# A change to a kernel

A Trainium2 kernel in raw Bass. Each change is traced through the code before it is run; then its result is given, and at the end why.

## The reference

~~~python
import numpy as np
import jax
import jax.numpy as jnp
def _softmax(x, axis=-1):
    return jax.nn.softmax(x, axis=axis)
def _gelu(x):
    return jax.nn.gelu(x, approximate=True)
def _silu(x):
    return jax.nn.silu(x)
def _sigmoid(x):
    return jax.nn.sigmoid(x)
def _layernorm(x, axis=-1, eps=1e-05):
    m = jnp.mean(x, axis=axis, keepdims=True)
    v = jnp.var(x, axis=axis, keepdims=True)
    return (x - m) / jnp.sqrt(v + eps)
def _scatter_add(tgt, idx, src, axis=0):
    return tgt.at[idx].add(src)
def _segment_sum(src, seg, n):
    return jax.ops.segment_sum(src, seg, n)
kernel_name = 'mk_rec_standalone_d1_rec_r8_b4fa67'
def setup_inputs(seed: int=0):
    np.random.seed(seed)
    _w = jnp.asarray
    def _rec_inputs():
        import jax
        import jax.numpy as jnp
        _rk = jax.random.key(seed)
        r_x = -9.29491e-05 + 1.00016 * jax.random.normal(jax.random.fold_in(_rk, 1), (2048, 39, 64), jnp.float32)
        return r_x
    r_x = _rec_inputs()
    def _L0_rec_setup():
        import jax, jax.numpy as jnp
        import numpy as np
        key = jax.random.key(seed)
        ks = jax.random.split(key, 4)
        B, F, D, A = (256, 39, 64, 64)
        x = jax.random.normal(ks[0], (B, F, D), dtype=jnp.float32)
        W_w = jax.random.normal(ks[1], (D, A), dtype=jnp.float32) * (1.0 / np.sqrt(D))
        b_w = jnp.zeros((A,), dtype=jnp.float32)
        W_h = jax.random.normal(ks[2], (A,), dtype=jnp.float32) * (1.0 / np.sqrt(A))
        b_h = jnp.zeros((1,), dtype=jnp.float32)
        W_p = jax.random.normal(ks[3], (D, 1), dtype=jnp.float32) * (1.0 / np.sqrt(D))
        b_p = jnp.zeros((1,), dtype=jnp.float32)
        return {'x': x, 'W_w': W_w, 'b_w': b_w, 'W_h': W_h, 'b_h': b_h, 'W_p': W_p, 'b_p': b_p}
    _L0_rec_all = _L0_rec_setup()
    _L0_rec_in = {k: v for k, v in _L0_rec_all.items() if k in ('W_w', 'b_w', 'W_h', 'b_h', 'W_p', 'b_p')}
    del _L0_rec_all
    return {'r_x': r_x, 'L0_rec_W_w': _L0_rec_in['W_w'], 'L0_rec_b_w': _L0_rec_in['b_w'], 'L0_rec_W_h': _L0_rec_in['W_h'], 'L0_rec_b_h': _L0_rec_in['b_h'], 'L0_rec_W_p': _L0_rec_in['W_p'], 'L0_rec_b_p': _L0_rec_in['b_p']}
def reference(r_x, L0_rec_W_w, L0_rec_b_w, L0_rec_W_h, L0_rec_b_h, L0_rec_W_p, L0_rec_b_p):
    import jax
    import jax.numpy as jnp
    def _L0_rec_ref(x, W_w, b_w, W_h, b_h, W_p, b_p):
        import jax, jax.numpy as jnp
        import numpy as np
        B, F, D = x.shape
        row, col = np.triu_indices(F, k=1)
        ip = x[:, row, :] * x[:, col, :]
        hidden = jax.nn.relu(jnp.einsum('bpd,da->bpa', ip, W_w) + b_w)
        logits = jnp.einsum('bpa,a->bp', hidden, W_h) + b_h[0]
        a = jax.nn.softmax(logits, axis=1)[:, :, None]
        pooled = jnp.sum(a * ip, axis=1)
        return pooled @ W_p + b_p
    y = _L0_rec_ref(r_x, L0_rec_W_w, L0_rec_b_w, L0_rec_W_h, L0_rec_b_h, L0_rec_W_p, L0_rec_b_p)
    return y
_drawn_inputs = setup_inputs
def setup_inputs(seed=0):
    import zlib
    import numpy as np
    out = dict(_drawn_inputs(seed))
    spreads = {'L0_rec_b_w': (0.0, 0.1)}
    factors = {}
    for name, (base, spread) in spreads.items():
        noise = np.random.default_rng([zlib.crc32(name.encode()), seed]).standard_normal(out[name].shape)
        drawn = base * np.exp(spread * noise) if base else spread * noise
        out[name] = jnp.asarray(drawn.astype(out[name].dtype))
    for name, factor in factors.items():
        out[name] = (out[name] * factor).astype(out[name].dtype)
    return out
~~~

## The kernel

This version passes the check below. Lines that stand in the diff are not repeated here, as marked.

~~~python
import concourse.bass as bass
from concourse import mybir
from contextlib import ExitStack
def bass_pairwise_attention_pooling(
    nc: bass.Bass,
    x: bass.AP,
    w_hidden: bass.AP,
    b_hidden: bass.AP,
    w_logit: bass.AP,
    b_logit: bass.AP,
    w_out: bass.AP,
    b_out: bass.AP,
    y: bass.AP,
):
    fp32 = mybir.dt.float32
    ALU = mybir.AluOpType
    ACT = mybir.ActivationFunctionType
    AX = mybir.AxisListType
    BATCHES, FIELDS, D = x.shape
    A = w_hidden.shape[1]
    P = 2 * D
    assert P == 128 and A == D and FIELDS % 2 == 1
    HALF = BATCHES // 2
    OFFSETS = FIELDS // 2
    PAIRS = FIELDS * OFFSETS
    WIDE = FIELDS + OFFSETS
    QUADS = 4
    STEPS = HALF // QUADS
    GROUP_STEPS = P // 2 // QUADS
    GROUPS = STEPS // GROUP_STEPS
    BLOCK_STEPS = 4
    BLOCKS = STEPS // BLOCK_STEPS
    GROUP_BLOCKS = GROUP_STEPS // BLOCK_STEPS
    ROW_DUOS = BLOCK_STEPS * QUADS // 2
    BLOCK_DUOS = 2 * ROW_DUOS
    ROWS = D + FIELDS
    TILE = 32
    LINE = 2 * TILE
# ... lines 39 to 77 stand in the diff
    gram = nc.dram_tensor("gram", [BATCHES, FIELDS, WIDE], fp32, kind="Internal").ap()
    gram_blocks = gram.rearrange("(v u p h) i w -> h u i v p w", h=2, v=BLOCKS, u=2)
    gram_rows = gram.rearrange("(t q h) i w -> h q t (i w)", h=2, q=QUADS)
    y_rows_dram = y.rearrange("(g c) o -> g (c o)", g=GROUPS)
    ctx = ExitStack()
    with ctx:
        def sb(name, shape, dt=fp32):
            return ctx.enter_context(nc.sbuf_tensor(name, shape, dt))
        def ps(name, shape):
            return ctx.enter_context(nc.psum_tensor(name, shape, fp32))
        def sem(name):
            return ctx.enter_context(nc.semaphore(name))
        w_tiles = sb("w_tiles", [P, P])
        b_col = sb("b_col", [P, 1])
        wp_col = sb("wp_col", [P, 1])
        bh_col = sb("bh_col", [P, 1])
        bp_col = sb("bp_col", [P, 1])
        head_cols = sb("head_cols", [P, 2, TILE + GROUP_STEPS - 1])
        head_w = sb("head_w", [P, BLOCK_STEPS, 2, TILE])
        ident = sb("ident", [P, P])
        first_x_rows = sb("first_x_rows", [ROWS, 2 * ROW_DUOS, D])
        x_rows = sb("x_rows", [P, BLOCK_DUOS, 2, TILE])
        x_wide = sb("x_wide", [P, BLOCK_DUOS, LINE])
        x_scaled = sb("x_scaled", [P, BLOCK_DUOS, FIELDS])
# ... lines 102 to 108 stand in the diff
        exps = sb("exps", [P, 2, HCOLS])
        weighted = sb("weighted", [P, 2 * HCOLS])
        exp_sum = sb("exp_sum", [P, 1])
        pooled = sb("pooled", [P, 1])
        inv_sum = sb("inv_sum", [P, 1])
        y_all = sb("y_all", [P, GROUPS])
        y_rows = sb("y_rows", [GROUPS, P])
        z = ps("z", [P, 3, 2, BANK])
# ... lines 117 to 122 stand in the diff
        wp_col_loaded = sem("wp_col_loaded")
        scalars_loaded = sem("scalars_loaded")
        head_w_ready = sem("head_w_ready")
        ident_ready = sem("ident_ready")
        first_x_loaded = [sem(f"first_x_loaded{i}") for i in range(3)]
        x_loaded = sem("x_loaded")
        x_cols_ready = sem("x_cols_ready")
        x_turned = sem("x_turned")
        x_spread = sem("x_spread")
# ... lines 132 to 138 stand in the diff
        z_ready = sem("z_ready")
# ... lines 140 to 145 stand in the diff
        exps_ready = sem("exps_ready")
        pooled_ready = sem("pooled_ready")
        inv_ready = sem("inv_ready")
        y_ready = sem("y_ready")
        y_turned = sem("y_turned")
        y_rows_ready = sem("y_rows_ready")
        y_stored = sem("y_stored")
        N_SCALARS = 2
        GRAM_DMAS = 8
        VALUE_DMAS = 2 * QUADS
        block = ctx.enter_context(nc.Block())
        @block.sync
        def _(sp):
            def load(v):
                if isinstance(v, int) and v == 1:
                    sp.wait_ge(x_rows_zeroed, 1)
                else:
                    sp.wait_ge(x_spread, v + 1)
                for h in range(2):
                    for e in range(2):
                        for j, (first, rows) in enumerate(PIECES):
                            at = h * D + e * TILE
                            sp.dma_start(x_rows[at:at + rows, :, j, :],
# ... lines 169 to 175 stand in the diff
                        rows = gram_blocks[h, u, :, bass.ds(v, 1), :, :]
                        sp.dma_start(rows[:, :, :, 0:FIELDS],
# ... lines 178 to 184 stand in the diff
                    for h in range(2):
                        at = 32 * q + GROUP_STEPS * h
# ... lines 187 to 194 stand in the diff
            for h in range(2):
                sp.dma_start(b_col[h * D:(h + 1) * D, :],
                             b_hidden.rearrange("(a o) -> a o", o=1)).then_inc(b_col_loaded, 16)
            for h in range(2):
                sp.dma_start(wp_col[h * D:(h + 1) * D, :], w_out).then_inc(wp_col_loaded, 16)
            sp.wait_ge(zeroed, 1)
            for h in range(2):
                for b in range(2):
                    at = GROUP_STEPS - 1 + GROUP_STEPS * (h ^ b)
                    sp.dma_start(head_cols[h * D:(h + 1) * D, b, at:at + 1],
                                 w_logit.rearrange("(a o) -> a o", o=1)).then_inc(head_cols_loaded, 16)
            for col, scalar in ((bh_col, b_logit), (bp_col, b_out)):
# ... lines 207 to 228 stand in the diff
        @block.gpsimd
        def _(pool):
            nc.gpsimd.memset(ident[:, :], 0.0).then_inc(ident_ready, 1)
            pool.wait_ge(ident_ready, 1)
            nc.gpsimd.affine_select(out=ident[:, :], in_=ident[:, :], compare_op=ALU.not_equal, fill=1.0, base=0,
                                    pattern=[[-1, P]], channel_multiplier=1).then_inc(ident_ready, 1)
            def place_heads(step):
                pool.wait_ge(logits_done, step - BLOCK_STEPS + 1)
# ... lines 237 to 247 stand in the diff
                nc.gpsimd.tensor_copy(head_w[:, step, :, :], head_cols[:, :, at:at + TILE]).then_inc(head_w_ready, 1)
            for step in range(BLOCK_STEPS, STEPS):
                place_heads(step)
# ... lines 251 to 263 stand in the diff
                nc.vector.tensor_copy(x_wide[:, :, FIELDS:WIDE], x_wide[:, :, 0:OFFSETS]).then_inc(x_spread, 1)
                nc.vector.tensor_scalar(x_scaled[:, :, :], x_wide[:, :, 0:FIELDS], wp_col[:, 0:1], None,
                                        ALU.mult).then_inc(x_scaled_ready, 1)
            def spread_first():
                dve.wait_ge(x_cols_ready, 1)
                cols = z[:, FIRST_X[0][2], 0, 0:QUADS * FIELDS].rearrange("p (q f) -> p q f", f=FIELDS)
                nc.vector.tensor_copy(x_wide[:, 0:QUADS, 0:FIELDS], cols).then_inc(x_spread, 1)
                nc.vector.tensor_copy(x_wide[:, 0:QUADS, FIELDS:WIDE], cols[:, :, 0:OFFSETS]).then_inc(x_spread, 1)
            def multiply(v, i, duos=slice(0, QUADS), ready=prod_ready):
                first, stride, count = QUADS * i + duos.start, duos.step or 1, len(range(QUADS)[duos])
                x0 = x_wide[:, first:first + 1, 0:FIELDS]
                one = bass.AP(x0.tensor, x0.offset, [x0.ap[0], [stride * LINE, count], [1, FIELDS], [0, OFFSETS]])
                x1 = x_wide[:, first:first + 1, 1:1 + FIELDS]
                other = bass.AP(x1.tensor, x1.offset, [x1.ap[0], [stride * LINE, count], [1, FIELDS], [1, OFFSETS]])
                p0 = prod[:, i, PAIRS * duos.start:PAIRS * duos.start + 1]
                out = bass.AP(p0.tensor, p0.offset, [p0.ap[0], [stride * PAIRS, count], [OFFSETS, FIELDS], [1, OFFSETS]])
                if i == 0:
                    dve.wait_ge(x_spread, v + 2)
                if not (isinstance(v, int) and v == 0):
                    dve.wait_ge(z_ready, ITEMS * (v - 1) + place(THIRDS * i + THIRDS - 1) + 1)
                elif i in (1, 2):
                    dve.wait_ge(act_spread, 2 * i)
                nc.vector.tensor_tensor(out, one, other, ALU.mult).then_inc(ready, 1)
            def find_max(g):
                if isinstance(g, int) and g == GROUPS - 1:
                    dve.wait_ge(logits_done, GROUP_STEPS * (g + 1))
                    found = logits[:, :, 0:HCOLS]
                else:
                    dve.wait_ge(logits_free, g + 2)
                    found = logits_copy[:, :, :]
                nc.vector.tensor_reduce(neg_max[:, :], found, AX.XY, ALU.max, negate=True).then_inc(max_ready, 1)
# ... lines 295 to 325 stand in the diff
            for i in range(1, BLOCK_STEPS):
                multiply(0, i)
# ... lines 328 to 342 stand in the diff
                                  ).then_inc(y_rows_ready, 1)
        @block.scalar
        def _(act):
            def spread_rest():
                for i, (u, batches, slot) in enumerate(FIRST_X[1:]):
                    first, end = batches.start // 2, batches.stop // 2
                    act.wait_ge(x_cols_ready, i + 2)
                    cols = z[:, slot, u, first * FIELDS:end * FIELDS].rearrange("p (q f) -> p q f", f=FIELDS)
                    wide = x_wide[:, ROW_DUOS * u + first:ROW_DUOS * u + end, :]
                    nc.scalar.copy(wide[:, :, 0:FIELDS], cols).then_inc(act_spread, 1)
                    nc.scalar.copy(wide[:, :, FIELDS:WIDE], cols[:, :, 0:OFFSETS]).then_inc(act_spread, 1)
            def rectify(v, j):
# ... lines 355 to 372 stand in the diff
            def exponentials(g, taken):
                act.wait_ge(bias_ready, g + 1)
                if not (isinstance(g, int) and g == 0):
                    act.wait_ge(pooled_ready, g)
# ... lines 377 to 395 stand in the diff
            block_work(2, 0, 1)
            block_work(3, 1, 1)
# ... lines 398 to 407 stand in the diff
            def transpose(slot, u, duos):
                rows = slice(u * D, u * D + FIELDS)
                for d in duos:
                    duo = first_x_rows[rows, 2 * d:2 * d + 2, :].rearrange("f h d -> f (h d)")
# ... lines 412 to 417 stand in the diff
                        for h in range(2):
                            row, col, duo = h * D, (h ^ u) * D, u * ROW_DUOS + d
                            last = nc.tensor.matmul(z[col:col + FIELDS, GRAM_SLOT, u, FIELDS * d:FIELDS * (d + 1)],
                                                    x_scaled[row:row + D, duo, :], x_wide[row:row + D, duo, 0:FIELDS],
                                                    start=True, stop=True, tile_position=(row, col))
                last.then_inc(z_ready, 1)
            def chunk(v, j):
                i, k = j // THIRDS, j % THIRDS
                for a in range(0, A, TILE):
# ... lines 427 to 433 stand in the diff
                last.then_inc(z_ready, 1)
            def hidden_layer(v, j):
                i, k = j // THIRDS, j % THIRDS
                if isinstance(v, int) and v == 0 and i == 0:
                    pe.wait_ge(first_prod_ready if k == 0 else prod_ready, 1)
                elif k == 0:
                    pe.wait_ge(prod_ready, BLOCK_STEPS * v + i + 1)
                before = reads_before(j, v)
                if before is not None:
# ... lines 443 to 469 stand in the diff
                        part, row, b = half ^ c, c * A, q // 2
                        first, cols = q % 2 * PAIRS + part * HCOLS, HCOLS - part
                        last = nc.tensor.matmul(logits[TILE * q:TILE * (q + 1), part, 0:cols],
                                                head_w[row:row + A, e, b, :],
                                                hidden[row:row + A, e, b, first:first + cols],
                                                start=False, stop=True, skip_group_check=True,
                                                tile_position=(row, TILE * q))
                return last
            def first_half(v, i):
                pe.wait_ge(head_w_ready, BLOCK_STEPS * v + i + 1)
                pe.wait_ge(z_read, ITEMS * v + place(THIRDS * i + THIRDS - 1) + 1)
                nc.tensor.sem_inc(z_claimed, 1)
                logit_half(i, i % 2).then_inc(half_done, 1)
            def second_half(v, i):
# ... lines 484 to 496 stand in the diff
                chunks(9)
                first_half(v, 1)
                chunks(10, 11)
                second_half(v, 1)
                chunks(0)
                first_half(v, 2)
                chunks(1)
                second_half(v, 2)
                if following:
                    cross_work(v + 1)
                chunks(3)
# ... lines 508 to 531 stand in the diff
_INS = ['r_x', 'L0_rec_W_w', 'L0_rec_b_w', 'L0_rec_W_h', 'L0_rec_b_h', 'L0_rec_W_p', 'L0_rec_b_p']
_OUTS = [((2048, 1), 'float32')]
def kernel(**inputs):
    import numpy as _np
    import concourse.bacc as _bacc
    from concourse import mybir as _mybir
    from concourse.bass_utils import run_bass_kernel_spmd as _run
    nc = _bacc.Bacc("TRN2", target_bir_lowering=False, num_devices=1)
    arrays, args = {}, []
    for name in _INS:
        a = _np.ascontiguousarray(inputs[name])
        arrays[f"in_{name}_dram"] = a
        args.append(nc.dram_tensor(f"in_{name}_dram", a.shape, _mybir.dt.from_np(a.dtype), kind="ExternalInput").ap())
    for i, (shape, dtype) in enumerate(_OUTS):
        dt = _mybir.dt.from_np(_np.dtype(dtype))
        args.append(nc.dram_tensor(f"out_{i}_dram", shape, dt, kind="ExternalOutput").ap())
    bass_pairwise_attention_pooling(nc, *args)
    r = _run(nc, [arrays], core_ids=[0])
    return r.results[0]["out_0_dram"]
~~~

## The check

Each version is built for the chip and then run in the instruction-level simulator with its race detector on. The run must end, and the outputs must be finite and agree with the reference within bounds. A version can fail by a data race, a semaphore race, a deadlock, NaN or inf, wrong values, a read of memory that it has not written, or a refusal by the build. The simulator fills memory that was never written with NaN and refuses most reads of bytes that still belong to an earlier tile.

## Change 1, to the kernel above

~~~diff
--- before.py
+++ after.py
@@ -39,39 +39,32 @@
     assert D == 2 * TILE and FIELDS >= TILE and WIDE <= LINE
     FIRST_FIELD = FIELDS - TILE
     PIECES = ((FIRST_FIELD, TILE), (0, FIRST_FIELD))
-    assert GROUP_BLOCKS == 4 and GROUPS % 2 == 0
+    assert GROUP_BLOCKS == 4
     BANK = 512
     HCOLS = (PAIRS + 1) // 2
     THIRDS = 3
     CHUNKS = THIRDS * BLOCK_STEPS
     ITEMS = CHUNKS + 1
-    CROSS_AT, FIRST_CROSS_AT = 2, 6
+    CROSS_AT = 2
     CHUNK = 2 * PAIRS // THIRDS
     XCOLS = ROW_DUOS * FIELDS
     LOWEST = -3.0e38
     assert XCOLS <= BANK and CHUNK <= BANK and CHUNK * THIRDS == 2 * PAIRS
-    def cross_at(v):
-        return FIRST_CROSS_AT if isinstance(v, int) and v == 0 else CROSS_AT
-    def place(item, v=1):
-        return cross_at(v) if item == "gram" else item + (item >= cross_at(v))
-    FIRST_SLOTS = (1, 0, 2, 1, 2, 0, 1, 2, 0, 1, 0, 2)
     SLOTS = (1, 0, 1, 0, 2, 0, 1, 2, 0, 1, 0, 2)
     GRAM_SLOT = 2
-    X_CHUNK = 2
-    HELD = 8
-    def slot_of(item, v=1):
-        if item == "gram":
-            return GRAM_SLOT
-        return (FIRST_SLOTS if isinstance(v, int) and v == 0 else SLOTS)[item]
+    HELD = 5
+    def place(item):
+        return CROSS_AT if item == "gram" else item + (item >= CROSS_AT)
+    def slot_of(item):
+        return GRAM_SLOT if item == "gram" else SLOTS[item]
     def reads_before(item, v):
-        everything = (*range(CHUNKS), "gram")
-        slot, at = slot_of(item, v), place(item, v)
-        same = [place(other, v) for other in everything if slot_of(other, v) == slot and place(other, v) < at]
+        others = [place(other) for other in (*range(CHUNKS), "gram") if slot_of(other) == slot_of(item)]
+        same = [at for at in others if at < place(item)]
         if same:
             return ITEMS * v + max(same) + 1
         if isinstance(v, int) and v == 0:
             return None
-        return ITEMS * (v - 1) + max(place(other) for other in everything if slot_of(other) == slot) + 1
+        return ITEMS * (v - 1) + max(others) + 1
     FIRST_X = ((0, slice(0, ROW_DUOS), 2), (0, slice(ROW_DUOS, 2 * ROW_DUOS), 0), (1, slice(0, 2 * ROW_DUOS), 2))
     first_x_dram = x.rearrange("(v u b) f d -> u f v b d", v=BLOCKS, u=2)
     x_rows_dram = x.rearrange("(v p h) f (e d) -> h e f v p d", v=BLOCKS, h=2, e=2)
@@ -102,7 +95,7 @@
         prod = sb("prod", [P, BLOCK_STEPS, QUADS * PAIRS])
         hidden = sb("hidden", [P, BLOCK_STEPS, 2, 2 * PAIRS])
         gram_out = sb("gram_out", [P, 2, 2, ROW_DUOS, FIELDS])
-        values = sb("values", [P, 2, 2 * HCOLS])
+        values = sb("values", [P, 2 * HCOLS])
         neg_max = sb("neg_max", [P, 1])
         exp_bias = sb("exp_bias", [P, 1])
         logits_copy = sb("logits_copy", [P, 2, HCOLS])
@@ -117,6 +110,7 @@
         logits = ps("logits", [P, 2, BANK])
         zeroed = sem("zeroed")
         x_rows_zeroed = sem("x_rows_zeroed")
+        z_cleared = sem("z_cleared")
         w_loaded = sem("w_loaded")
         head_cols_loaded = sem("head_cols_loaded")
         b_col_loaded = sem("b_col_loaded")
@@ -132,7 +126,7 @@
         act_spread = sem("act_spread")
         x_scaled_ready = sem("x_scaled_ready")
         gram_written = [sem(f"gram_written{i}") for i in range(2)]
-        values_loaded = [sem(f"values_loaded{i}") for i in range(2)]
+        values_loaded = sem("values_loaded")
         first_prod_ready = sem("first_prod_ready")
         prod_ready = sem("prod_ready")
         z_claimed = sem("z_claimed")
@@ -140,6 +134,7 @@
         z_read = sem("z_read")
         half_done = sem("half_done")
         logits_done = sem("logits_done")
+        logits_opened = sem("logits_opened")
         max_ready = sem("max_ready")
         bias_ready = sem("bias_ready")
         logits_free = sem("logits_free")
@@ -169,7 +164,7 @@
                                          x_rows_dram[h, e, first:first + rows, bass.ds(v, 1), :, :]
                                          ).then_inc(x_loaded, 16)
             def write_gram(v, slot):
-                sp.wait_ge(z_read, ITEMS * v + place("gram", v) + 1)
+                sp.wait_ge(z_read, ITEMS * v + place("gram") + 1)
                 for u in range(2):
                     for h in range(2):
                         at = (h ^ u) * D
@@ -178,7 +173,9 @@
                                      gram_out[at:at + FIELDS, slot, u, :, :]).then_inc(gram_written[slot], 16)
                         sp.dma_start(rows[:, :, :, FIELDS:WIDE],
                                      gram_out[at:at + FIELDS, slot, u, :, 0:OFFSETS]).then_inc(gram_written[slot], 16)
-            def load_values(g, slot):
+            def load_values(g):
+                if not (isinstance(g, int) and g == 0):
+                    sp.wait_ge(pooled_ready, g)
                 for written in gram_written:
                     sp.wait_ge(written, 16 * GRAM_DMAS * (GROUP_BLOCKS // 2) * (g + 1))
                 for q in range(QUADS):
@@ -187,8 +184,8 @@
                         first = gram_rows[h, q, bass.ds(GROUP_STEPS * g, GROUP_STEPS), 1:2]
                         bands = bass.AP(first.tensor, first.offset,
                                         [first.ap[0], [WIDE + 1, FIELDS], [1, OFFSETS]])
-                        sp.dma_start(values[at:at + GROUP_STEPS, slot, 0:PAIRS].rearrange(
-                            "p (i k) -> p i k", k=OFFSETS), bands).then_inc(values_loaded[slot], 16)
+                        sp.dma_start(values[at:at + GROUP_STEPS, 0:PAIRS].rearrange(
+                            "p (i k) -> p i k", k=OFFSETS), bands).then_inc(values_loaded, 16)
             for i, (u, batches, _) in enumerate(FIRST_X):
                 sp.dma_start(first_x_rows[u * D:u * D + FIELDS, batches, :],
                              first_x_dram[u, :, 0, batches, :]).then_inc(first_x_loaded[i], 16)
@@ -207,22 +204,17 @@
                 sp.dma_start(col[:, :],
                              scalar.rearrange("(a o) -> a o", o=1).broadcast_to((P, 1))).then_inc(scalars_loaded, 16)
             load(1)
-            def group(g, pairs, last=False):
+            def group(g, last=False):
                 for m in range(GROUP_BLOCKS):
                     v = GROUP_BLOCKS * g + m
-                    if m == GROUP_BLOCKS - 1 and not (isinstance(g, int) and g < 2):
-                        sp.wait_ge(pooled_ready, g - 1)
                     write_gram(v, m % 2)
                     if not (last and m >= GROUP_BLOCKS - 2):
                         load(v + 2)
-                load_values(g, pairs)
-            group(0, 0)
-            group(1, 1)
-            with sp.Fori(1, GROUPS // 2 - 1) as k:
-                group(2 * k, 0)
-                group(2 * k + 1, 1)
-            group(GROUPS - 2, 0)
-            group(GROUPS - 1, 1, last=True)
+                load_values(g)
+            group(0)
+            with sp.Fori(1, GROUPS - 1) as g:
+                group(g)
+            group(GROUPS - 1, last=True)
             sp.wait_ge(y_rows_ready, 1)
             sp.dma_start(y_rows_dram, y_rows[:, :]).then_inc(y_stored, 16)
             sp.wait_ge(y_stored, 16)
@@ -237,11 +229,6 @@
                 at = GROUP_STEPS - 1 - step % GROUP_STEPS
                 nc.gpsimd.tensor_copy(head_w[:, step % BLOCK_STEPS, :, :],
                                       head_cols[:, :, at:at + TILE]).then_inc(head_w_ready, 1)
-            pool.wait_ge(x_spread, 2)
-            pool.wait_ge(act_spread, 4)
-            pool.wait_ge(wp_col_loaded, 16 * 2)
-            nc.gpsimd.tensor_scalar(x_scaled[:, :, :], x_wide[:, :, 0:FIELDS], wp_col[:, 0:1], None,
-                                    ALU.mult).then_inc(x_scaled_ready, 1)
             pool.wait_ge(head_cols_loaded, 16 * 4)
             for step in range(BLOCK_STEPS):
                 at = GROUP_STEPS - 1 - step
@@ -251,13 +238,14 @@
         @block.vector
         def _(dve):
             nc.vector.memset(head_cols[:, :, :], 0.0).then_inc(zeroed, 1)
+            nc.vector.memset(z[TILE:D, GRAM_SLOT, 0, QUADS * FIELDS:XCOLS], 0.0).then_inc(z_cleared, 1)
             nc.vector.memset(x_rows[:, :, 1, :], 0.0).then_inc(x_rows_zeroed, 1)
-            nc.vector.memset(values[:, :, PAIRS:2 * HCOLS], 0.0)
+            nc.vector.memset(values[:, PAIRS:2 * HCOLS], 0.0)
             nc.vector.memset(logits[:, 1, PAIRS - HCOLS:HCOLS], LOWEST).then_inc(logits_free, 1)
             def spread(v):
                 dve.wait_ge(x_loaded, 16 * 4 * len(PIECES) * v)
                 dve.wait_ge(prod_ready, BLOCK_STEPS * v)
-                dve.wait_ge(z_ready, ITEMS * (v - 1) + place("gram", v - 1) + 1)
+                dve.wait_ge(z_ready, ITEMS * (v - 1) + place("gram") + 1)
                 nc.vector.transpose(x_wide[:, :, :].rearrange("p q f -> p (q f)"),
                                     x_rows[:, :, :, :].rearrange("p q j d -> p (q j d)")).then_inc(x_turned, 1)
                 dve.wait_ge(x_turned, v)
@@ -295,31 +283,33 @@
                 dve.wait_ge(max_ready, g + 1)
                 nc.vector.tensor_scalar(exp_bias[:, :], neg_max[:, :], bh_col[:, 0:1], bh_col[:, 0:1],
                                         ALU.subtract, ALU.add).then_inc(bias_ready, 1)
-            def pool_group(g, slot, loads):
+            def pool_group(g):
                 dve.wait_ge(exps_ready, g + 1)
-                dve.wait_ge(values_loaded[slot], 16 * VALUE_DMAS * loads)
+                dve.wait_ge(values_loaded, 16 * VALUE_DMAS * (g + 1))
                 nc.vector.tensor_tensor_reduce(out=weighted[:, :], in0=exps[:, :, :].rearrange("p b n -> p (b n)"),
-                                               in1=values[:, slot, :], scale=1.0, scalar=0.0,
+                                               in1=values[:, :], scale=1.0, scalar=0.0,
                                                op0=ALU.mult, op1=ALU.add, accum_out=pooled[:, :]).then_inc(pooled_ready, 1)
                 nc.vector.reciprocal(inv_sum[:, :], exp_sum[:, :]).then_inc(inv_ready, 1)
                 dve.wait_ge(pooled_ready, g + 1)
                 dve.wait_ge(inv_ready, g + 1)
                 nc.vector.tensor_scalar(y_all[:, bass.ds(g, 1)], pooled[:, :], inv_sum[:, 0:1], bp_col[:, 0:1],
                                         ALU.mult, ALU.add).then_inc(y_ready, 1)
-            def block_work(v, ended=None, more=True):
+            def block_work(v, to_max=None, to_pool=None, more=True):
                 multiply(v, 0)
-                if ended is not None:
-                    find_max(ended[0])
+                if to_max is not None:
+                    find_max(to_max)
                 multiply(v, 1)
                 multiply(v, 2)
-                if ended is not None:
-                    pool_group(*ended)
+                if to_pool is not None:
+                    pool_group(to_pool)
                 multiply(v, 3)
                 if more:
                     spread(v + 1)
-            def group(g, ended=None):
-                for m in range(1, GROUP_BLOCKS + 1):
-                    block_work(GROUP_BLOCKS * g + m, ended=ended if m == 1 else None)
+            def group(g):
+                block_work(GROUP_BLOCKS * g + 1, to_max=g - 1)
+                block_work(GROUP_BLOCKS * g + 2, to_pool=g - 1)
+                block_work(GROUP_BLOCKS * g + 3)
+                block_work(GROUP_BLOCKS * g + 4)
             spread_first()
             multiply(0, 0, slice(0, QUADS, 2), first_prod_ready)
             multiply(0, 0, slice(1, QUADS, 2))
@@ -328,15 +318,15 @@
             dve.wait_ge(wp_col_loaded, 16 * 2)
             spread(1)
             dve.wait_ge(scalars_loaded, 16 * N_SCALARS)
-            group(0)
-            with dve.Fori(0, (GROUPS - 2) // 2) as k:
-                group(2 * k + 1, (2 * k, 0, k + 1))
-                group(2 * k + 2, (2 * k + 1, 1, k + 1))
-            block_work(BLOCKS - 3, ended=(GROUPS - 2, 0, GROUPS // 2))
-            block_work(BLOCKS - 2)
+            for v in range(1, GROUP_BLOCKS + 1):
+                block_work(v)
+            with dve.Fori(1, GROUPS - 1) as g:
+                group(g)
+            block_work(BLOCKS - 3, to_max=GROUPS - 2)
+            block_work(BLOCKS - 2, to_pool=GROUPS - 2)
             block_work(BLOCKS - 1, more=False)
             find_max(GROUPS - 1)
-            pool_group(GROUPS - 1, 1, GROUPS // 2)
+            pool_group(GROUPS - 1)
             dve.wait_ge(y_turned, 1)
             nc.vector.tensor_copy(y_rows[:, :].rearrange("g (t e) -> g t e", t=GROUP_STEPS),
                                   z[0:GROUPS, 0, 0, 0:P].rearrange("g (e t) -> g t e", t=GROUP_STEPS)
@@ -355,18 +345,18 @@
                 i, k = j // THIRDS, j % THIRDS
                 if k == 0 and not (isinstance(v, int) and v == 0):
                     act.wait_ge(logits_done, BLOCK_STEPS * (v - 1) + i + 1)
-                act.wait_ge(z_ready, ITEMS * v + place(j, v) + 1)
-                nc.scalar.activation(hidden[:, i, :, CHUNK * k:CHUNK * (k + 1)], z[:, slot_of(j, v), :, 0:CHUNK],
+                act.wait_ge(z_ready, ITEMS * v + place(j) + 1)
+                nc.scalar.activation(hidden[:, i, :, CHUNK * k:CHUNK * (k + 1)], z[:, slot_of(j), :, 0:CHUNK],
                                      ACT.Relu, bias=b_col[:, 0:1]).then_inc(z_read, 1)
             def copy_gram(v, slot, writes):
-                act.wait_ge(z_ready, ITEMS * v + place("gram", v) + 1)
+                act.wait_ge(z_ready, ITEMS * v + place("gram") + 1)
                 if not (isinstance(writes, int) and writes == 0):
                     act.wait_ge(gram_written[slot], 16 * GRAM_DMAS * writes)
                 nc.scalar.copy(gram_out[0:ROWS, slot, :, :, :],
                                z[0:ROWS, GRAM_SLOT, :, 0:XCOLS].rearrange("p u (d f) -> p u d f", f=FIELDS)
                                ).then_inc(z_read, 1)
             def copy_logits(g):
-                act.wait_ge(logits_done, GROUP_STEPS * (g + 1))
+                act.wait_ge(logits_opened, g + 2)
                 if not (isinstance(g, int) and g == 0):
                     act.wait_ge(exps_ready, g)
                 nc.scalar.copy(logits_copy[:, :, :], logits[:, :, 0:HCOLS]).then_inc(logits_free, 1)
@@ -377,19 +367,23 @@
                     act.wait_ge(inv_ready, g)
                 nc.scalar.activation(exps[:, :, :], taken, ACT.Exp, bias=exp_bias[:, 0:1],
                                      accum_out=exp_sum[:, :]).then_inc(exps_ready, 1)
-            def block_work(v, slot, writes, ended=None):
+            def block_work(v, slot, writes, to_copy=None, to_exp=None):
                 for j in range(CHUNKS):
                     rectify(v, j)
-                    if j == cross_at(v) - 1:
+                    if j == CROSS_AT - 1:
                         copy_gram(v, slot, writes)
-                    if j == 4 and ended is not None:
-                        copy_logits(ended)
-                    if j == 10 and ended is not None:
-                        exponentials(ended, logits_copy[:, :, :])
+                    if j == 4 and to_copy is not None:
+                        copy_logits(to_copy)
+                    if j == 9 and to_exp is not None:
+                        exponentials(to_exp, logits_copy[:, :, :])
             for h in range(2):
                 for c in range(2):
                     act.dma_start(w_tiles[h * D:(h + 1) * D, c * A:(c + 1) * A], w_hidden).then_inc(w_loaded, 16)
             spread_rest()
+            act.wait_ge(x_spread, 2)
+            act.wait_ge(act_spread, 4)
+            act.wait_ge(wp_col_loaded, 16 * 2)
+            nc.scalar.mul(x_scaled[:, :, :], x_wide[:, :, 0:FIELDS], wp_col[:, 0:1]).then_inc(x_scaled_ready, 1)
             act.wait_ge(b_col_loaded, 16 * 2)
             block_work(0, 0, 0)
             block_work(1, 1, 0)
@@ -398,10 +392,11 @@
             with act.Fori(1, GROUPS - 1) as g:
                 for m in range(GROUP_BLOCKS):
                     block_work(GROUP_BLOCKS * g + m, m % 2, GROUP_BLOCKS // 2 * g + m // 2,
-                               ended=g - 1 if m == 0 else None)
+                               to_copy=g - 1 if m == 0 else None, to_exp=g - 1 if m == 1 else None)
             for m in range(GROUP_BLOCKS):
                 v = BLOCKS - GROUP_BLOCKS + m
-                block_work(v, m % 2, v // 2, ended=GROUPS - 2 if m == 0 else None)
+                block_work(v, m % 2, v // 2, to_copy=GROUPS - 2 if m == 0 else None,
+                           to_exp=GROUPS - 2 if m == 1 else None)
             exponentials(GROUPS - 1, logits[:, :, 0:HCOLS])
         @block.tensor
         def _(pe):
@@ -412,6 +407,9 @@
                     last = nc.tensor.matmul(z[:, slot, u, FIELDS * d:FIELDS * (d + 1)], duo, ident[rows, rows],
                                             is_transpose=True, start=True, stop=True, tile_position=(u * D, 0))
                 last.then_inc(x_cols_ready, 1)
+            def run_up(count):
+                for _ in range(count):
+                    nc.tensor.matmul(z[:, slot_of(0), 0, 0:P], ident[:, :], ident[:, :], start=True, stop=True)
             def gram_matrices(v):
                 for d in range(ROW_DUOS):
                     for u in range(2):
@@ -427,7 +425,7 @@
                     for b in range(2):
                         for h in range(2):
                             row, col, first = h * D, (h ^ b) * A + a, 2 * PAIRS * b + CHUNK * k
-                            last = nc.tensor.matmul(z[col:col + TILE, slot_of(j, v), b, 0:CHUNK],
+                            last = nc.tensor.matmul(z[col:col + TILE, slot_of(j), b, 0:CHUNK],
                                                     w_tiles[row:row + D, col:col + TILE],
                                                     prod[row:row + D, i, first:first + CHUNK],
                                                     start=True, stop=True, tile_position=(row, col))
@@ -443,27 +441,30 @@
                     pe.wait_ge(z_read, before)
                 elif j == 1:
                     pe.wait_ge(act_spread, 2)
-                elif j == X_CHUNK:
-                    pe.wait_ge(x_spread, 2)
-                    pe.wait_ge(act_spread, 4)
                 nc.tensor.sem_inc(z_claimed, 1)
                 chunk(v, j)
             def cross_work(v):
-                j = cross_at(v)
+                j = CROSS_AT
                 pe.wait_ge(x_scaled_ready, v + 1)
                 if j % THIRDS == 0:
                     pe.wait_ge(prod_ready, BLOCK_STEPS * v + j // THIRDS + 1)
-                for item in ("gram", j):
-                    pe.wait_ge(z_read, reads_before(item, v))
+                if isinstance(v, int) and v == 0:
+                    pe.wait_ge(x_spread, 2)
+                    pe.wait_ge(act_spread, 4)
+                else:
+                    pe.wait_ge(z_read, reads_before("gram", v))
+                pe.wait_ge(z_read, reads_before(j, v))
                 nc.tensor.sem_inc(z_claimed, 1)
                 gram_matrices(v)
                 chunk(v, j)
             def open_logits():
                 for b in range(2):
                     for q in range(QUADS):
-                        nc.tensor.matmul(logits[TILE * q:TILE * (q + 1), b, HCOLS + 1:HCOLS + 3],
-                                         w_tiles[b * D:(b + 1) * D, 0:TILE], w_tiles[b * D:(b + 1) * D, 0:2],
-                                         start=True, stop=True, skip_group_check=True, tile_position=(b * D, TILE * q))
+                        last = nc.tensor.matmul(logits[TILE * q:TILE * (q + 1), b, HCOLS + 1:HCOLS + 3],
+                                                w_tiles[b * D:(b + 1) * D, 0:TILE], w_tiles[b * D:(b + 1) * D, 0:2],
+                                                start=True, stop=True, skip_group_check=True,
+                                                tile_position=(b * D, TILE * q))
+                last.then_inc(logits_opened, 1)
             def logit_half(e, half):
                 for q in range(QUADS):
                     for c in range(2):
@@ -484,13 +485,15 @@
                 pe.wait_ge(half_done, BLOCK_STEPS * v + i + 1)
                 nc.tensor.sem_inc(z_claimed, 1)
                 logit_half(i, 1 - i % 2).then_inc(logits_done, 1)
-            def block_work(v, following=True):
+            def block_work(g, v, following=True):
                 def chunks(*js):
                     for j in js:
                         if j >= HELD:
                             hidden_layer(v, j)
                         elif following:
                             hidden_layer(v + 1, j)
+                chunks(5, 6, 7)
+                pe.wait_ge(logits_free, g + 1)
                 first_half(v, 0)
                 chunks(8)
                 second_half(v, 0)
@@ -508,24 +511,28 @@
                 first_half(v, 3)
                 chunks(4)
                 second_half(v, 3)
-                chunks(5, 6, 7)
             pe.wait_ge(ident_ready, 2)
+            run_up(4)
+            pe.wait_ge(z_cleared, 1)
             for i, (u, batches, slot) in enumerate(FIRST_X):
                 pe.wait_ge(first_x_loaded[i], 16)
                 transpose(slot, u, range(batches.start // 2, batches.stop // 2))
+                if i == 1:
+                    run_up(1)
+            run_up(1)
             pe.wait_ge(w_loaded, 16 * 4)
-            for j in range(FIRST_CROSS_AT):
+            for j in range(CROSS_AT):
                 hidden_layer(0, j)
             cross_work(0)
-            for j in range(FIRST_CROSS_AT + 1, HELD):
+            for j in range(CROSS_AT + 1, HELD):
                 hidden_layer(0, j)
+            pe.wait_ge(logits_free, 1)
             with pe.Fori(0, GROUPS) as g:
-                pe.wait_ge(logits_free, g + 1)
                 nc.tensor.sem_inc(z_claimed, 1)
                 open_logits()
                 with pe.Fori(0, GROUP_BLOCKS - (g + 1) // GROUPS) as m:
-                    block_work(GROUP_BLOCKS * g + m)
-            block_work(BLOCKS - 1, following=False)
+                    block_work(g, GROUP_BLOCKS * g + m)
+            block_work(GROUPS - 1, BLOCKS - 1, following=False)
             pe.wait_ge(y_ready, GROUPS)
             nc.tensor.matmul(z[0:GROUPS, 0, 0, 0:P], y_all[:, :], ident[:, :],
                              is_transpose=True, start=True, stop=True).then_inc(y_turned, 1)
~~~

### Trace

1. Hunks in order.
- Constants: `FIRST_SLOTS`, `cross_at` and `X_CHUNK` go. `HELD` goes from 8 to 5. Block 0 uses `SLOTS` and `CROSS_AT = 2`.
- `values` loses its slot axis. `values_loaded` becomes one semaphore. `z_cleared` and `logits_opened` are new.
- SP: `load_values(g)` waits `pooled_ready >= g`, one group per trip.
- Pool: the first `x_scaled` product and its three waits are removed.
- DVE: new memset of `z[32:64, 2, 0, 156:312]`. `find_max` sits in block 4g+1, `pool_group` in block 4g+2.
- ACT: takes the first `x_scaled` product. `copy_logits` waits `logits_opened >= g+2`. Exp moves to block m = 1, j = 9.
- PE: `run_up` matmuls, new `cross_work(0)` waits, `open_logits` increments `logits_opened`. `chunks(5, 6, 7)` and the `logits_free` wait move to the head of `block_work`.

2. Numbers. FIELDS 39, PAIRS 741, HCOLS 371, CHUNK 494, XCOLS 312, ITEMS 13, GROUPS 16, BLOCKS 64. The index pair `(slot, u)` of `z` names one bank. Places: chunks 0 and 1 at 0 and 1, gram at 2, chunk j ≥ 2 at j+1.

3. PE item order. Prologue: chunk 0, chunk 1, gram with chunk 2, chunks 3, 4. `block_work(v)`: 5, 6, 7, 8, 9, 10, 11 of v, then 0, 1, cross, 3, 4 of v+1. That is place order, matching ACT's `rectify` and `copy_gram` order. Slots by place: slot 0 at 1, 4, 6, 9, 11. Slot 1 at 0, 3, 7, 10. Slot 2 at 2, 5, 8, 12. `reads_before(2, 0)` = 1, chunk 3 gives 2, chunk 4 gives 3, gram of v ≥ 1 gives 13(v-1)+13. Each names the previous reader of the slot. The counts agree.

4. `run_up` writes bank (1,0), columns 0:128. `FIRST_X` uses banks (2,0), (0,0), (2,1), so no other engine is on (1,0). Chunk 0 overwrites it with `start=True` later in PE order. The Trainium skill, "PSUM — Partial Sum Buffer", states that matmuls start and complete in program order. `ident` is covered by `ident_ready >= 2`. The transposes use row tile `u*D` on other banks.

5. New memset. It writes bank (2,0) before `pe.wait_ge(z_cleared, 1)` releases the first transpose into that bank. `copy_gram(0)` reads `z[0:103, 2, :, 0:312]`. In bank (2,0), gram writes rows 0:39 and 64:103, the first transpose writes all rows in columns 0:156, and the memset supplies rows 39:64 of 156:312. In bank (2,1) the third transpose covers columns 0:312 on all rows. Every byte read has a writer. DVE's `spread_first` read follows `x_cols_ready >= 1`, downstream of `z_cleared`.

6. First-block slot reuse. Chunk 1 writes slot 0 after `act_spread >= 2`, which covers ACT's two copies out of (0,0). `gram_matrices(0)` waits `x_spread >= 2`, `act_spread >= 4`, `x_scaled_ready >= 1`. The removed `X_CHUNK` waits are thereby carried over. ACT's `mul` repeats Pool's three waits, with a `[P,1]` SBUF scale, a legal ACT operand. `spread(1)` rewrites `x_scaled` after `z_ready >= 3`, which is gram(0) done, and gram(0) followed the `mul`.

7. `logits_free` counts. The DVE memset gives 1, `copy_logits(g)` gives g+2. `open_logits` for g = 0 follows `pe.wait_ge(logits_free, 1)`. `first_half` of group g follows `logits_free >= g+1`, that is `copy_logits(g-1)`. The accumulating writes are ordered after the copy.

8. Does `open_logits` collide with ACT's copy? For g ≥ 1 it is now issued with no `logits_free` wait, but `copy_logits(g-1)` waits `logits_opened >= g+1`, the increment of open g (open 0 gives 1). The increment sits on the last matmul, and matmuls complete in order, so it also implies the last `second_half` of group g-1 has finished. That replaces the dropped `logits_done` wait. The previous copy, `copy_logits(g-2)`, finished before the `first_half` calls of group g-1. `open_logits` clears bits only and writes columns 372:374, outside `0:HCOLS`, so the data survive for the copy. The first accumulating matmuls then overwrite. The pad column of half 1 keeps LOWEST.

9. Row tiles. The last `logit_half` writes both banks from both row tiles, and `open_logits` follows at once. Before the change, `chunks(5, 6, 7)` and the `logits_free` wait lay between. The PSUM page warns that writes from different row tiles into one bank need synchronisation. The last half has i = 3, half = 0: c = 0 writes part 0 from row 0, c = 1 writes part 1 from row 64. `open_logits` writes bank b from row b·64. The row tile per bank is identical, so there is no conflict. After open, `first_half(v, 0)` has half 0, the same mapping, and for g ≥ 1 is also ordered through `logits_opened` then `logits_free`.

10. Deadlock, PE against ACT. With v = 4g, PE runs open g after chunk 4 of v, issued in `block_work(v-1)`. ACT reaches `copy_logits(g-1)` after `rectify(v, 4)`. PE chunks 5, 6, 7 need `z_read` through places 4, 3, 5, all before the copy. Then PE waits for the copy, which waits `exps_ready >= g-1`, met earlier on ACT. Open 15 gives 16, which `copy_logits(14)` needs. There is no cycle.

11. Deadlock through DVE. `find_max(g-1)` comes after `multiply(4g+1, 0)` and needs the copy in ACT block 4g, which needs only products of block 4g. Exp(g-1) at ACT block 4g+1, j = 9, needs `bias_ready >= g`, already given, and `prod_ready` for (4g+1, 3), issued before any pool wait. `pool_group(g-1)` follows `multiply(4g+2, 2)`, which needs `z_ready` for chunk 8 of block 4g+1, and Exp needs nothing from later DVE work. Exp's `pooled_ready >= g-1` was met in block 4g-2.

12. Single `values` buffer. `load_values(g)` waits `pooled_ready >= g`, pool(g-1) in DVE block 4g+2. SP reaches it after `write_gram(4g+3)` and `load(4g+5)`, which need later DVE progress, so the wait is met. SP's `load(4g+5)` waits `x_spread >= 4g+6`, the spread of block 4g+4, ending DVE block 4g+3. `load_values(g)` then precedes pool(g) in block 4g+6. DVE's `spread(4g+6)` needs `load(4g+6)`, issued after `load_values(g)`, which beside `pooled_ready >= g` waits only on gram writes already issued. `values_loaded >= 128(g+1)` is exact because the next batch is held behind `pooled_ready`. In the last group the `load` calls are skipped, and `pooled_ready >= 15` comes in DVE block 62.

13. `logits_copy` rewrite. `copy_logits(g)` waits `exps_ready >= g`, which is Exp(g-1), the last reader of the old copy and downstream of `find_max(g-1)`. `neg_max` and `exp_bias` rewrites follow `logits_free >= g+2`, hence Exp(g-1).

14. Final group. Exp(15) reads `logits` after `bias_ready >= 16`, which follows `logits_done >= 256`. The first line of the `find_max` tail is printed; the first lines of `logit_half` and `transpose` neighbours appear complete.

15. Weighing. No printed line leaves a hazard open. The riskiest new access is `open_logits` without `logits_free`, closed by `act.wait_ge(logits_opened, g + 2)` and the matching row tiles. The residual risk is `run_up` against chunk 0 in bank (1,0), different tiling with queue order only, separated in time by `first_prod_ready`. A pass is forecast.

Verdict before the run: it passes the check (chance of passing: 72 in 100).

### Result

The version passed the check. It also gave the right result on a Trainium2 chip.

## Why change 1 passed

A near version read memory that it had not written, or went out of bounds:

~~~text
RuntimeError: Attempt to read data for psum tensor z (id: 1) accessed memory that's partially uninitialized
~~~

From that version to this one:

~~~diff
--- before.py
+++ after.py
@@ -111,4 +111,5 @@
         zeroed = sem("zeroed")
         x_rows_zeroed = sem("x_rows_zeroed")
+        z_cleared = sem("z_cleared")
         w_loaded = sem("w_loaded")
         head_cols_loaded = sem("head_cols_loaded")
@@ -238,4 +239,5 @@
         def _(dve):
             nc.vector.memset(head_cols[:, :, :], 0.0).then_inc(zeroed, 1)
+            nc.vector.memset(z[TILE:D, GRAM_SLOT, 0, QUADS * FIELDS:XCOLS], 0.0).then_inc(z_cleared, 1)
             nc.vector.memset(x_rows[:, :, 1, :], 0.0).then_inc(x_rows_zeroed, 1)
             nc.vector.memset(values[:, PAIRS:2 * HCOLS], 0.0)
@@ -382,6 +384,5 @@
             act.wait_ge(act_spread, 4)
             act.wait_ge(wp_col_loaded, 16 * 2)
-            nc.scalar.activation(x_scaled[:, :, :], x_wide[:, :, 0:FIELDS], ACT.Copy, scale=wp_col[:, 0:1]
-                                 ).then_inc(x_scaled_ready, 1)
+            nc.scalar.mul(x_scaled[:, :, :], x_wide[:, :, 0:FIELDS], wp_col[:, 0:1]).then_inc(x_scaled_ready, 1)
             act.wait_ge(b_col_loaded, 16 * 2)
             block_work(0, 0, 0)
@@ -513,4 +514,5 @@
             pe.wait_ge(ident_ready, 2)
             run_up(4)
+            pe.wait_ge(z_cleared, 1)
             for i, (u, batches, slot) in enumerate(FIRST_X):
                 pe.wait_ge(first_x_loaded[i], 16)
~~~

The weak spot was `copy_gram(0)`, which reads `z[0:ROWS, GRAM_SLOT, :, 0:XCOLS]`: rows 0:103, columns 0:312 of both banks of slot 2. `gram_matrices` writes only rows 0:39 and 64:103. The first transpose fills bank (2,0) in columns 0:156 only, while the third covers 0:312 of bank (2,1). That leaves rows 39:64, columns 156:312 of bank (2,0) without a writer.

In the kernel before the change, `FIRST_SLOTS` put chunks 2 and 4 into slot 2 ahead of `FIRST_CROSS_AT` = 6, and they wrote all rows over 0:494. With gram at place 2, it is the first item in that slot.

`nc.vector.memset(z[TILE:D, GRAM_SLOT, 0, QUADS * FIELDS:XCOLS], 0.0)` covers rows 32:64 of those columns. `pe.wait_ge(z_cleared, 1)` keeps it ahead of the transpose into the same bank, as the Trainium skill, "PSUM — Partial Sum Buffer", requires for two engines on one bank and quadrant.

The deciding rule comes from the check and the message: a read of partly unwritten memory is refused. The near version lacked the memset and stopped on "psum tensor z". The message names no instruction, but the memset is the only differing line that writes `z`, and `copy_gram(0)` is the only read of its columns before a chunk fills them. The other difference computes `x_scaled`, which lies in SBUF. `write_gram` sends only rows 0:39 and 64:103, so those bytes would likely not reach the output on a chip (not run).

The trace in hindsight. The forecast was right. Step 5 decided it, naming the unwritten rows 39:64, columns 156:312, and the memset; step 15 ranked `open_logits` riskier and omitted it. Step 12 holds on `load(4g+5)`: `x_spread` is v+2 after `spread(v)`, so 4g+6 is `spread(4g+4)`, which ends block 4g+3, after pool(g-1) in block 4g+2, and the wait is met. Its "In the last group the `load` calls are skipped" is too wide: only the two at m >= 2 are skipped. Step 13's "follow `logits_free >= g+2`" fails for g = 15, where `find_max` waits on `logits_done`; there `pool_group(GROUPS - 2)`, earlier in DVE's program, has already waited for Exp(14). Step 15's "separated in time by `first_prod_ready`" holds only for `run_up(4)`: the product behind that semaphore needs only the first transpose, so the two later `run_up(1)` calls are ordered before chunk 0 by the PE queue alone. The run settles the `run_up` doubt for this schedule.

To carry over. When a change reorders which item first uses a PSUM slot, list the rows and columns of every wide copy out of that slot on the first trip and name a writer for each, since earlier, wider matmuls may have been filling the gaps.
